# A change to a kernel

A Trainium2 kernel in Tile. Each change is traced through the code before it is run; then its result is given, and at the end why.

## The reference

~~~python
import numpy as np
import jax
import jax.numpy as jnp
def _softmax(x, axis=-1):
    return jax.nn.softmax(x, axis=axis)
def _gelu(x):
    return jax.nn.gelu(x, approximate=True)
def _silu(x):
    return jax.nn.silu(x)
def _sigmoid(x):
    return jax.nn.sigmoid(x)
def _layernorm(x, axis=-1, eps=1e-5):
    m = jnp.mean(x, axis=axis, keepdims=True)
    v = jnp.var(x, axis=axis, keepdims=True)
    return (x - m) / jnp.sqrt(v + eps)
def _scatter_add(tgt, idx, src, axis=0):
    return tgt.at[idx].add(src)
def _segment_sum(src, seg, n):
    return jax.ops.segment_sum(src, seg, n)
kernel_name = 'mk_adj_preln_d2_adj_512_f6270d'
def setup_inputs(seed: int = 0):
    np.random.seed(seed)
    _w = jnp.asarray
    def _rec_inputs():
        import jax
        import jax.numpy as jnp
        _gk = jax.random.key(seed)
        x = -0.0002928 + 1 * jax.random.normal(jax.random.fold_in(_gk, 1), (4096, 512), jnp.float32)
        _a = jax.random.bernoulli(jax.random.fold_in(_gk, 2), 0.00390625, (4096, 4096))
        _a = jnp.logical_or(_a, jnp.swapaxes(_a, -1, -2))
        _a = jnp.logical_or(_a, jnp.eye(4096, dtype=bool))
        _af = _a.astype(jnp.float32)
        _af = _af * jax.random.uniform(jax.random.fold_in(_gk, 3), (4096, 4096), jnp.float32, 0.05, 1)
        adj = _af
        return x, adj
    x, adj = _rec_inputs()
    def _L0_gnn_setup():
        import jax, jax.numpy as jnp
        import numpy as np
        N = 8192
        DIN = 512
        DOUT = 512
        key = jax.random.key(seed)
        k1, k2, k3 = jax.random.split(key, 3)
        x = jax.random.normal(k1, (N, DIN), dtype=jnp.float32)
        adj = jax.random.uniform(k2, (N, N), dtype=jnp.float32)
        W = jax.random.normal(k3, (DIN, DOUT), dtype=jnp.float32) * (1.0 / np.sqrt(DIN))
        b = jnp.zeros((DOUT,), dtype=jnp.float32)
        return {'x': x, 'adj': adj, 'W': W, 'b': b}
    _L0_gnn_all = _L0_gnn_setup()
    _L0_gnn_in = {k: v for k, v in _L0_gnn_all.items() if k in ('W', 'b', )}
    del _L0_gnn_all
    def _L1_gnn_setup():
        import jax, jax.numpy as jnp
        import numpy as np
        ALPHA = 0.2
        NEG_INF = -1000000000000.0
        key = jax.random.key(seed)
        k1, k2, k3, k4, k5 = jax.random.split(key, 5)
        N, F = (4096, 512)
        inp = jax.random.normal(k1, (N, F), dtype=jnp.float32)
        adj = jax.random.randint(k2, (N, N), 0, 2).astype(jnp.float32)
        W = jax.random.normal(k3, (F, F), dtype=jnp.float32) * (1.414 / np.sqrt(F))
        a = jax.random.normal(k4, (2 * F, 1), dtype=jnp.float32) * 0.05
        wtrans = jax.random.normal(k5, (2 * F, F), dtype=jnp.float32) * (1.414 / np.sqrt(1.5 * F))
        return {'inp': inp, 'adj': adj, 'W': W, 'a': a, 'wtrans': wtrans}
    _L1_gnn_all = _L1_gnn_setup()
    _L1_gnn_in = {k: v for k, v in _L1_gnn_all.items() if k in ('W', 'a', 'wtrans', )}
    del _L1_gnn_all
    return {
        "x": x,
        "adj": adj,
        "L0_gnn_W": _L0_gnn_in["W"],
        "L0_gnn_b": _L0_gnn_in["b"],
        "L1_gnn_W": _L1_gnn_in["W"],
        "L1_gnn_a": _L1_gnn_in["a"],
        "L1_gnn_wtrans": _L1_gnn_in["wtrans"],
    }
def reference(x, adj, L0_gnn_W, L0_gnn_b, L1_gnn_W, L1_gnn_a, L1_gnn_wtrans):
    import jax
    import jax.numpy as jnp
    def _L0_gnn_ref(x, adj, W, b):
        import jax, jax.numpy as jnp
        import numpy as np
        N = 8192
        DIN = 512
        DOUT = 512
        rowsum = adj.sum(axis=1)
        d_inv_sqrt = jnp.where(rowsum > 0, rowsum ** (-0.5), 0.0)
        normalized_adj = d_inv_sqrt[:, None] * adj * d_inv_sqrt[None, :]
        support = normalized_adj @ x
        out = support @ W + b
        return jax.nn.relu(out)
    def _L1_gnn_ref(inp, adj, W, a, wtrans):
        import jax, jax.numpy as jnp
        import numpy as np
        ALPHA = 0.2
        NEG_INF = -1000000000000.0
        F_out = W.shape[1]
        h = inp @ W
        Wh1 = h @ a[:F_out, :]
        Wh2 = h @ a[F_out:, :]
        e = jax.nn.leaky_relu(Wh1 + Wh2.T, ALPHA)
        mask = adj > 0
        attention = jax.nn.softmax(jnp.where(mask, e, NEG_INF), axis=1)
        negative_attention = -jax.nn.softmax(jnp.where(mask, -e, NEG_INF), axis=1)
        h_prime = attention @ inp
        h_prime_negative = negative_attention @ inp
        h_prime_double = jnp.concatenate([h_prime, h_prime_negative], axis=1)
        new_h_prime = h_prime_double @ wtrans
        return jax.nn.elu(new_h_prime)
    h = jnp.maximum(_layernorm(x, axis=-1), 0.0)
    x = x + _L0_gnn_ref(h, adj, L0_gnn_W, L0_gnn_b)
    h = jnp.maximum(_layernorm(x, axis=-1), 0.0)
    x = x + _L1_gnn_ref(h, adj, L1_gnn_W, L1_gnn_a, L1_gnn_wtrans)
    return x
~~~

## The kernel

This version passes the check below. Lines that stand in the diff are not repeated here, as marked.

~~~python
from contextlib import ExitStack
import concourse.bass as bass
import concourse.tile as tile
from concourse import bass_isa, mybir
from concourse._compat import with_exitstack
# ... lines 6 to 11 stand in the diff
PSUM = bass.MemoryType.PSUM
DRAM = bass.MemoryType.DRAM
P = 128
IB = 512
# ... lines 16 to 241 stand in the diff
        def make_rows(b):
            def tile_of(pool, tag):
                return pool.tile([P, IB], F32, tag=tag, name=f"{tag}_{b}")
            s_ps = bank(f"s_ps{b}")
            for it in range(NT):
                k = b * NT + it
                s_bc = small.tile([P, P], F32, tag="s_bc", name=f"s_bc{k}")
                nc.vector.tensor_scalar(s_bc, ones, s_all[:, k : k + 1], None, ALU.mult)
                nc.tensor.transpose(s_ps[:, it * P : (it + 1) * P], s_bc, ident)
            s = tile_of(tmp, "s")
            nc.scalar.copy(s, s_ps)
            top = [tile_of(tmp, f"top{g}") for g in range(2)]
            for g in range(2):
                nc.gpsimd.partition_all_reduce(
                    top[g], run_max[b][g], P, bass_isa.ReduceOp.max
                )
            a1, b1, a2, b2 = (tile_of(rows, n) for n in ("a1", "b1", "a2", "b2"))
            slope = a1
            nc.vector.tensor_scalar(
                slope, top[0], 0.5 * NEG, 1.0 - ALPHA, ALU.is_lt, ALU.mult
            )
            z = top[0]
            nc.vector.tensor_tensor(z, top[0], s, ALU.add)
            nc.vector.scalar_tensor_tensor(slope, slope, ALPHA, z, ALU.add, ALU.mult)
            nc.vector.tensor_tensor(z, z, slope, ALU.max)
            nc.vector.tensor_tensor(a1, s, z, ALU.subtract)
            nc.vector.scalar_tensor_tensor(b1, s, ALPHA, z, ALU.mult, ALU.subtract)
            z = top[1]
            nc.vector.tensor_tensor(z, s, top[1], ALU.subtract)
            nc.vector.scalar_tensor_tensor(z, z, ALPHA, z, ALU.mult, ALU.max)
            nc.vector.tensor_tensor(a2, z, s, ALU.subtract)
            nc.vector.scalar_tensor_tensor(b2, s, -ALPHA, z, ALU.mult, ALU.add)
            row[b] = ((a1, b1), (a2, b2))
        def weights_tile(b, g, j):
            a_row, b_row = row[b][g]
            p = p_pool.tile([P, IB], F32, tag="p", name=f"p{b}_{g}_{j}")
            bias = (t_all, nt_all)[g]
            nc.scalar.activation(p, a_row, AF.Identity, bias=bias[:, j : j + 1])
            nc.vector.scalar_tensor_tensor(
                p,
                b_row,
                t02_all[:, j : j + 1],
                p,
                (ALU.add, ALU.subtract)[g],
                (ALU.max, ALU.min)[g],
            )
            nc.vector.scalar_tensor_tensor(
                p, nm[b, j // 2][:, j % 2, :], NEG, p, ALU.mult, ALU.add
            )
            nc.scalar.activation(p, p, AF.Exp)
            return p
        def inverse_sums(b, g, total):
            cs = bank(f"cs{b}_{g}")
            for it in range(NT):
                nc.tensor.matmul(
                    cs[:, it : it + 1],
                    total[:, it * P : (it + 1) * P],
                    ones[:, 0:1],
                    start=True,
                    stop=True,
                )
            rl = small.tile([P, NT], F32, tag=f"rl{g}", name=f"rl{b}_{g}")
            nc.vector.reciprocal(rl, cs[:, 0:NT])
            if g:
                nc.vector.tensor_scalar(rl, rl, -1.0, None, ALU.mult)
            return rl
        def finish1(b, u, rl0, total1):
            rl = (rl0, inverse_sums(b, 1, total1))
            for it in range(NT):
                j = b * NT + it
                x1 = work.tile([P, F], F32, tag="x1", name=f"x1_{j}")
                nc.gpsimd.dma_start(out=x1, in_=x1_dram[j])
                pg = [bank(f"o1_{j}_{g}") for g in range(2)]
                for g in range(2):
                    for c in range(FC):
                        nc.tensor.matmul(
                            pg[g],
                            u[g][:, c, it * P : (it + 1) * P],
                            wt_sb[:, g * FC + c, :],
                            start=c == 0,
                            stop=c == FC - 1,
                        )
                y = work.tile([P, F], F32, tag="y", name=f"y1_{j}")
                nc.vector.tensor_scalar(y, pg[0], rl[0][:, it : it + 1], None, ALU.mult)
                nc.vector.scalar_tensor_tensor(
                    y, pg[1], rl[1][:, it : it + 1], y, ALU.mult, ALU.add
                )
                e = work.tile([P, F], F32, tag="e", name=f"e{j}")
                nc.vector.tensor_scalar(e, y, 0.0, None, ALU.min)
                nc.scalar.activation(e, e, AF.Exp)
# ... lines 332 to 337 stand in the diff
            u, total, rl0 = {}, {}, None
            for g in range(2):
                acc = [bank(f"u{b}_{g}_{c}") for c in range(FC)]
                total[g] = small.tile([P, IB], F32, tag=f"tot{g}", name=f"tot{b}_{g}", bufs=1)
                for j in range(NJ):
                    step = g * NJ + j
                    if b + 1 < NB:
                        if step % 3 == 0 and step // 3 < NP:
                            max_unit(b + 1, step // 3)
                        if step == 3 * NP + 2:
                            make_rows(b + 1)
                    if g == 0 and j == 3 and pending is not None:
                        finish1(*pending)
                    if g == 1 and j == 4:
                        rl0 = inverse_sums(b, 0, total[0])
                    p = weights_tile(b, g, j)
                    for c in range(FC):
                        nc.tensor.matmul(
                            acc[c],
                            inp[j][:, c * P : (c + 1) * P],
                            p,
                            start=j == 0,
                            stop=j == NJ - 1,
                        )
                    if j == 0:
                        nc.gpsimd.tensor_copy(total[g], p)
                    else:
                        nc.gpsimd.tensor_tensor(total[g], total[g], p, ALU.add)
                u[g] = u_pool.tile([P, FC, IB], F32, tag=f"u{g}", name=f"u_sb{b}_{g}")
                for c in range(FC):
                    if c % 2:
                        nc.vector.tensor_copy(u[g][:, c, :], acc[c])
                    else:
# ... lines 371 to 376 stand in the diff
    from concourse.bass_utils import run_bass_kernel_spmd
    n, f = x.shape
    arrays = {
        "in_x": x,
        "in_adj": adj,
        "in_adj_t": adj.T,
        "in_w0": L0_gnn_W,
        "in_b0": L0_gnn_b.reshape(1, f),
        "in_w1_t": L1_gnn_W.T,
        "in_a": L1_gnn_a.reshape(-1, P).T,
        "in_wtrans": L1_gnn_wtrans,
    }
    arrays = {k: np.ascontiguousarray(v) for k, v in arrays.items()}
    nc = bacc.Bacc("TRN2", target_bir_lowering=False, num_devices=1)
    args = [
        nc.dram_tensor(k, v.shape, mybir.dt.from_np(v.dtype), kind="ExternalInput").ap()
        for k, v in arrays.items()
    ]
    args.append(nc.dram_tensor("out", (n, f), F32, kind="ExternalOutput").ap())
    with tile.TileContext(nc) as tc:
        gcn_gat_kernel(tc, *args)
    r = run_bass_kernel_spmd(nc, [arrays], core_ids=[0])
    return r.results[0]["out"]
~~~

## The check

Each version is built for the chip and then run in the instruction-level simulator with its race detector on. The run must end, and the outputs must be finite and agree with the reference within bounds. A version can fail by a data race, a semaphore race, a deadlock, NaN or inf, wrong values, a read of memory that it has not written, or a refusal by the build. The simulator fills memory that was never written with NaN and refuses most reads of bytes that still belong to an earlier tile. Tile gives a tile its slot at its first write; tiles of one tag take their slots in the order in which the code first writes them, while other ready work may be reordered; a deadlock over slots is found when the kernel is built.

## Change 1, to the kernel above

~~~diff
--- before.py
+++ after.py
@@ -6,6 +6,9 @@
 from concourse.masks import make_identity
 F32 = mybir.dt.float32
 U8 = mybir.dt.uint8
+U16 = mybir.dt.uint16
+I32 = mybir.dt.int32
+BF16 = mybir.dt.bfloat16
 AF = mybir.ActivationFunctionType
 ALU = mybir.AluOpType
 AX = mybir.AxisListType
@@ -16,226 +19,69 @@
 EPS = 1e-5
 ALPHA = 0.2
 NEG = -1e12
+RB = 64
+WB = 16
+NQ = 4
+CAP = 480
+ROW_T = 512
+ROW_W = 516
+ROW = 548
+MAXS = 40.0
 TINY = 2.0**-110
-@with_exitstack
-def gcn_gat_kernel(
-    ctx: ExitStack,
-    tc: tile.TileContext,
-    x: bass.AP,
-    adj: bass.AP,
-    adj_t: bass.AP,
-    w0: bass.AP,
-    b0: bass.AP,
-    w1_t: bass.AP,
-    a_cols: bass.AP,
-    wtrans: bass.AP,
-    out: bass.AP,
+def dense_layer1(
+    tc, adj_t, wtrans, out, x1_dram, table, s_all, t_all, ident, ones, load_adj_t, bank
 ):
     nc = tc.nc
-    N, F = x.shape
-    NJ = N // P
+    N, F = out.shape
+    NJ, NB, NT, FC = N // P, N // IB, IB // P, F // P
     NP = NJ // 2
-    NB = N // IB
-    NT = IB // P
-    FC = F // P
-    RC = N // 4
-    const = ctx.enter_context(tc.tile_pool(name="const", bufs=1))
-    inp_pool = ctx.enter_context(tc.tile_pool(name="inp", bufs=1))
-    nm_even = ctx.enter_context(tc.tile_pool(name="nm_even", bufs=1))
-    ain = ctx.enter_context(tc.tile_pool(name="ain", bufs=4))
-    mrow = ctx.enter_context(tc.tile_pool(name="mrow", bufs=1))
-    qpool = ctx.enter_context(tc.tile_pool(name="q", bufs=2))
-    ps = ctx.enter_context(tc.tile_pool(name="ps", bufs=8, space=PSUM))
-    dram = ctx.enter_context(tc.tile_pool(name="dram", bufs=1, space=DRAM))
-    def bank(name):
-        return ps.tile([P, 512], F32, tag="ps", name=name)
-    ident = const.tile([P, P], F32, name="ident")
-    make_identity(nc, ident)
-    ones = const.tile([P, P], F32, name="ones")
-    nc.gpsimd.memset(ones, 1.0)
-    d_all = const.tile([P, NJ], F32, name="d_all")
-    s_all = const.tile([P, NJ], F32, name="s_all")
-    t_all = const.tile([P, NJ], F32, name="t_all")
-    nt_all = const.tile([P, NJ], F32, name="nt_all")
-    t02_all = const.tile([P, NJ], F32, name="t02_all")
-    inp = [inp_pool.tile([P, F], F32, tag=f"inp{j}", name=f"inp{j}") for j in range(NJ)]
-    x1_dram = [dram.tile([P, F], F32, tag=f"x1d{j}", name=f"x1d{j}") for j in range(NJ)]
+    QJ, QR = NJ // NQ, N // NQ + 1
     nm = {}
     run_max = {}
-    def load_adj_t(b, jp):
-        at = ain.tile([P, 2, IB], F32, tag="ain", name=f"at{b}_{jp}")
-        nc.sync.dma_start(
-            out=at,
-            in_=adj_t[jp * 2 * P : (jp + 1) * 2 * P, b * IB : (b + 1) * IB].rearrange(
-                "(c p) i -> p c i", p=P
-            ),
-        )
-        return at
-    def make_mask(pool, b, jp, at):
-        m = pool.tile([P, 2, IB], U8, tag=f"nm{jp}", name=f"nm{b}_{jp}")
-        nc.vector.tensor_scalar(m, at, 0.0, None, ALU.is_le)
-        nm[b, jp] = m
-    def fold_max(b, j):
-        m = nm[b, j // 2][:, j % 2, :]
-        if j == 0:
-            run_max[b] = [
-                mrow.tile([P, IB], F32, tag=f"run{g}", name=f"run{g}_{b}") for g in range(2)
-            ]
-        for g, bias in enumerate((t_all, nt_all)):
-            r = run_max[b][g]
-            q = r if j == 0 else qpool.tile([P, IB], F32, tag="q", name=f"q{b}_{j}_{g}")
-            nc.scalar.activation(q, m, AF.Identity, bias=bias[:, j : j + 1], scale=NEG)
-            if j:
-                nc.vector.tensor_tensor(r, r, q, ALU.max)
-    def rstd_of(pool, mv, extra, name):
-        v = pool.tile([P, 2], F32, tag="rv", name=f"rv{name}")
-        nc.vector.tensor_scalar(v[:, 0:1], mv[:, 1:2], EPS, None, ALU.add)
-        n = 1
-        if extra is not None:
-            nc.vector.tensor_scalar(v[:, 1:2], extra, TINY, None, ALU.max)
-            n = 2
-        r = pool.tile([P, 2], F32, tag="rr", name=f"rr{name}")
-        nc.vector.reciprocal(r[:, :n], v[:, :n])
-        nc.scalar.activation(r[:, :n], r[:, :n], AF.Sqrt)
-        return r
-    def mean_var(pool, xt, name):
-        st = pool.tile([P, 6], F32, tag="st", name=f"st{name}")
-        nc.vector.bn_stats(st, xt)
-        mv = pool.tile([P, 2], F32, tag="mv", name=f"mv{name}")
-        nc.vector.bn_aggr(mv, st)
-        return mv
-    with tc.tile_pool(name="hd", bufs=1) as hd_pool, tc.tile_pool(
-        name="w0", bufs=1
-    ) as w0_pool, tc.tile_pool(name="sup", bufs=1) as sup_pool, tc.tile_pool(
-        name="work0", bufs=2
-    ) as work, tc.tile_pool(name="small0", bufs=4) as small:
-        w0_sb = w0_pool.tile([P, FC, F], F32, name="w0_sb")
-        b_bc = w0_pool.tile([P, F], F32, name="b_bc")
-        wa_bc = [w0_pool.tile([P, F], F32, tag=f"wa{g}", name=f"wa{g}") for g in range(2)]
-        hd = {}
-        def load_weights():
-            nc.scalar.dma_start(out=w0_sb, in_=w0.rearrange("(c p) f -> p c f", p=P))
-            b_row = small.tile([1, F], F32, tag="b_row", name="b_row", bufs=1)
-            nc.scalar.dma_start(out=b_row, in_=b0)
-            nc.gpsimd.partition_broadcast(b_bc, b_row)
-            a_sb = small.tile([P, 2 * FC], F32, tag="a_sb", name="a_sb", bufs=1)
-            nc.scalar.dma_start(out=a_sb, in_=a_cols)
-            acc = [bank(f"wa_ps{g}") for g in range(2)]
-            for c in range(FC):
-                wt_c = work.tile([P, F], F32, tag="xt", name=f"w1t{c}")
-                nc.scalar.dma_start(out=wt_c, in_=w1_t[c * P : (c + 1) * P, :])
-                for g in range(2):
-                    a_bc = small.tile([P, P], F32, tag="a_bc", name=f"a_bc{g}_{c}", bufs=2)
-                    k = g * FC + c
-                    nc.vector.tensor_scalar(a_bc, ones, a_sb[:, k : k + 1], None, ALU.mult)
-                    nc.tensor.matmul(acc[g], a_bc, wt_c, start=c == 0, stop=c == FC - 1)
-            for g in range(2):
-                nc.scalar.copy(wa_bc[g], acc[g])
-        def prepare(j):
-            xt = work.tile([P, F], F32, tag="xt", name=f"xt{j}")
-            nc.scalar.dma_start(out=xt, in_=x[j * P : (j + 1) * P, :])
-            part = small.tile([P, 4], F32, tag="part", name=f"part{j}")
-            for c in range(4):
-                ar = ain.tile([P, RC], F32, tag="ain", name=f"ar{j}_{c}")
-                nc.sync.dma_start(
-                    out=ar, in_=adj[j * P : (j + 1) * P, c * RC : (c + 1) * RC]
-                )
-                if c % 2:
-                    nc.scalar.activation(ar, ar, AF.Identity, accum_out=part[:, c : c + 1])
-                else:
-                    nc.vector.tensor_reduce(part[:, c : c + 1], ar, AX.X, ALU.add)
-            rs = small.tile([P, 1], F32, tag="rs", name=f"rs{j}")
-            nc.vector.tensor_reduce(rs, part, AX.X, ALU.add)
-            mv = mean_var(small, xt, f"a{j}")
-            r = rstd_of(small, mv, rs, f"a{j}")
-            pos = small.tile([P, 1], F32, tag="pos", name=f"pos{j}")
-            nc.vector.tensor_scalar(pos, rs, 0.0, None, ALU.is_gt)
-            d = d_all[:, j : j + 1]
-            nc.vector.tensor_tensor(d, r[:, 1:2], pos, ALU.mult)
-            h = hd_pool.tile([P, F], F32, tag=f"hd{j}", name=f"hd{j}")
-            nc.vector.tensor_scalar(h, xt, mv[:, 0:1], r[:, 0:1], ALU.subtract, ALU.mult)
-            nc.vector.tensor_scalar(h, h, 0.0, d, ALU.max, ALU.mult)
-            hd[j] = h
-        def finish0(b, sup):
-            for it in range(NT):
-                j = b * NT + it
-                po = bank(f"o0_{j}")
-                for c in range(FC):
-                    nc.tensor.matmul(
-                        po,
-                        sup[:, c, it * P : (it + 1) * P],
-                        w0_sb[:, c, :],
-                        start=c == 0,
-                        stop=c == FC - 1,
-                    )
-                xt = work.tile([P, F], F32, tag="xt", name=f"xr{j}")
-                nc.gpsimd.dma_start(out=xt, in_=x[j * P : (j + 1) * P, :])
-                y = work.tile([P, F], F32, tag="y", name=f"y0_{j}")
-                nc.vector.scalar_tensor_tensor(
-                    y, po, d_all[:, j : j + 1], b_bc, ALU.mult, ALU.add
-                )
-                nc.vector.scalar_tensor_tensor(y, y, 0.0, xt, ALU.max, ALU.add)
-                nc.gpsimd.dma_start(out=x1_dram[j], in_=y)
-                mv = mean_var(small, y, f"b{j}")
-                r = rstd_of(small, mv, None, f"b{j}")
-                nc.vector.tensor_scalar(
-                    inp[j], y, mv[:, 0:1], r[:, 0:1], ALU.subtract, ALU.mult
-                )
-                nc.scalar.activation(inp[j], inp[j], AF.Relu)
-                for g, vec in enumerate((s_all, t_all)):
-                    prod = qpool.tile([P, F], F32, tag="q", name=f"prod{j}_{g}")
-                    nc.vector.tensor_tensor(prod, inp[j], wa_bc[g], ALU.mult)
-                    nc.vector.tensor_reduce(vec[:, j : j + 1], prod, AX.X, ALU.add)
-                tj = t_all[:, j : j + 1]
-                nc.vector.tensor_scalar(nt_all[:, j : j + 1], tj, -1.0, None, ALU.mult)
-                nc.vector.tensor_scalar(t02_all[:, j : j + 1], tj, ALPHA, None, ALU.mult)
-                fold_max(0, j)
-        pending = None
-        for b in range(NB):
-            acc = [bank(f"sup{b}_{c}") for c in range(FC)]
-            for jp in range(NP):
-                if b == 0:
-                    prepare(2 * jp)
-                    prepare(2 * jp + 1)
-                at = load_adj_t(b, jp)
-                if b == 0:
-                    make_mask(nm_even, b, jp, at)
-                for jj in range(2):
-                    j = 2 * jp + jj
-                    for c in range(FC):
-                        nc.tensor.matmul(
-                            acc[c],
-                            hd[j][:, c * P : (c + 1) * P],
-                            at[:, jj, :],
-                            start=j == 0,
-                            stop=j == NJ - 1,
-                        )
-                if b == 0 and jp == 1:
-                    load_weights()
-                if jp == 1 and pending is not None:
-                    finish0(*pending)
-            sup = sup_pool.tile([P, FC, IB], F32, tag="sup", name=f"sup_sb{b}")
-            for c in range(FC):
-                if c % 2:
-                    nc.vector.tensor_copy(sup[:, c, :], acc[c])
-                else:
-                    nc.scalar.copy(sup[:, c, :], acc[c])
-            pending = (b, sup)
-        finish0(*pending)
-    with tc.tile_pool(name="nm_odd", bufs=1) as nm_odd, tc.tile_pool(
-        name="wt", bufs=1
-    ) as wt_pool, tc.tile_pool(name="rows", bufs=2) as rows, tc.tile_pool(
-        name="tmp", bufs=1
-    ) as tmp, tc.tile_pool(name="p", bufs=6) as p_pool, tc.tile_pool(
-        name="u", bufs=1
-    ) as u_pool, tc.tile_pool(name="work1", bufs=2) as work, tc.tile_pool(
-        name="small1", bufs=2
-    ) as small:
+    with tc.tile_pool(name="inp", bufs=1) as inp_pool, tc.tile_pool(
+        name="nm_even", bufs=1
+    ) as nm_even, tc.tile_pool(name="nm_odd", bufs=1) as nm_odd, tc.tile_pool(
+        name="ain1", bufs=2
+    ) as ain, tc.tile_pool(name="mrow", bufs=1) as mrow, tc.tile_pool(
+        name="q", bufs=2
+    ) as qpool, tc.tile_pool(name="wt", bufs=1) as wt_pool, tc.tile_pool(
+        name="rows", bufs=1
+    ) as rows, tc.tile_pool(name="tmp", bufs=1) as tmp, tc.tile_pool(
+        name="p", bufs=3
+    ) as p_pool, tc.tile_pool(name="u", bufs=1) as u_pool, tc.tile_pool(
+        name="work1", bufs=1
+    ) as work, tc.tile_pool(name="small1", bufs=2) as small:
+        nt_all = small.tile([P, NJ], F32, tag="nt_all", name="nt_all", bufs=1)
+        nc.vector.tensor_scalar(nt_all, t_all, -1.0, None, ALU.mult)
+        t02_all = small.tile([P, NJ], F32, tag="t02_all", name="t02_all", bufs=1)
+        nc.vector.tensor_scalar(t02_all, t_all, ALPHA, None, ALU.mult)
+        inp = []
+        for j in range(NJ):
+            h = inp_pool.tile([P, F], F32, tag=f"inp{j}", name=f"inp{j}")
+            row = j // QJ * QR + j % QJ * P
+            nc.gpsimd.dma_start(out=h, in_=table[row : row + P, :F].bitcast(F32))
+            inp.append(h)
+        def make_mask(pool, b, jp, at):
+            m = pool.tile([P, 2, IB], U8, tag=f"nm{jp}", name=f"nm{b}_{jp}")
+            nc.vector.tensor_scalar(m, at, 0.0, None, ALU.is_le)
+            nm[b, jp] = m
+        def fold_max(b, j):
+            m = nm[b, j // 2][:, j % 2, :]
+            if j == 0:
+                run_max[b] = [
+                    mrow.tile([P, IB], F32, tag=f"run{g}", name=f"run{g}_{b}") for g in range(2)
+                ]
+            for g, bias in enumerate((t_all, nt_all)):
+                r = run_max[b][g]
+                q = r if j == 0 else qpool.tile([P, IB], F32, tag="q", name=f"q{b}_{j}_{g}")
+                nc.scalar.activation(q, m, AF.Identity, bias=bias[:, j : j + 1], scale=NEG)
+                if j:
+                    nc.vector.tensor_tensor(r, r, q, ALU.max)
         wt_sb = wt_pool.tile([P, 2 * FC, F], F32, name="wt_sb")
         nc.scalar.dma_start(out=wt_sb, in_=wtrans.rearrange("(c p) f -> p c f", p=P))
         row = {}
         def max_unit(b, jp):
-            at = load_adj_t(b, jp)
+            at = load_adj_t(ain, b, jp)
             make_mask(nm_odd if b % 2 else nm_even, b, jp, at)
             for jj in range(2):
                 fold_max(b, 2 * jp + jj)
@@ -332,6 +178,8 @@
                 nc.vector.scalar_tensor_tensor(y, y, 0.0, x1, ALU.max, ALU.add)
                 nc.vector.scalar_tensor_tensor(e, e, -1.0, y, ALU.add, ALU.add)
                 nc.gpsimd.dma_start(out=out[j * P : (j + 1) * P, :], in_=e)
+        for jp in range(NP):
+            max_unit(0, jp)
         make_rows(0)
         pending = None
         for b in range(NB):
@@ -371,6 +219,467 @@
                         nc.scalar.copy(u[g][:, c, :], acc[c])
             pending = (b, u, rl0, total[1])
         finish1(*pending)
+@with_exitstack
+def gcn_gat_kernel(
+    ctx: ExitStack,
+    tc: tile.TileContext,
+    x: bass.AP,
+    adj: bass.AP,
+    adj_t: bass.AP,
+    w0: bass.AP,
+    b0: bass.AP,
+    w1_t: bass.AP,
+    a_cols: bass.AP,
+    wtrans: bass.AP,
+    out: bass.AP,
+):
+    nc = tc.nc
+    N, F = x.shape
+    NJ = N // P
+    NP = NJ // 2
+    NB = N // IB
+    NT = IB // P
+    FC = F // P
+    RC = N // 4
+    NR = N // RB
+    NH = NR // 2
+    QN = N // NQ
+    QJ = NJ // NQ
+    QR = QN + 1
+    NK = NQ * CAP // P
+    WPR = RB // WB
+    RPT = NR // NQ
+    const = ctx.enter_context(tc.tile_pool(name="const", bufs=1))
+    ps = ctx.enter_context(tc.tile_pool(name="ps", bufs=8, space=PSUM))
+    dram = ctx.enter_context(tc.tile_pool(name="dram", bufs=1, space=DRAM))
+    def bank(name):
+        return ps.tile([P, 512], F32, tag="ps", name=name)
+    ident = const.tile([P, P], F32, name="ident")
+    make_identity(nc, ident)
+    ident16 = const.tile([P, P], BF16, name="ident16")
+    nc.vector.tensor_copy(ident16, ident)
+    ones = const.tile([P, P], F32, name="ones")
+    nc.gpsimd.memset(ones, 1.0)
+    d_all = const.tile([P, NJ], F32, name="d_all")
+    s_all = const.tile([P, NJ], F32, name="s_all")
+    t_all = const.tile([P, NJ], F32, name="t_all")
+    s_bc = const.tile([P, N], F32, name="s_bc")
+    wts = const.tile([P, WB], U16, name="wts")
+    for k in range(WB):
+        nc.gpsimd.memset(wts[:, k : k + 1], 1 << k)
+    base = const.tile([P, 1], F32, name="base")
+    for q in range(NQ):
+        nc.gpsimd.memset(base[q * NH : (q + 1) * NH, :], float(q * QR + QN))
+    sign = const.tile([P, 1], F32, name="sign")
+    nc.gpsimd.memset(sign[:RB, :], 1.0)
+    nc.gpsimd.memset(sign[RB:, :], -1.0)
+    keys1 = const.tile([P, QN], F32, name="keys1")
+    count = const.tile([P, 2], F32, name="count")
+    lst1 = const.tile([P, CAP], F32, name="lst1")
+    idx = [const.tile([P, NH, NK], I32, name=f"idx{g}") for g in range(2)]
+    x1_dram = [dram.tile([P, F], F32, tag=f"x1d{j}", name=f"x1d{j}") for j in range(NJ)]
+    table = [dram.tile([NQ * QR, ROW], I32, tag=f"table{g}", name=f"table{g}") for g in range(NQ)]
+    lst_dram = [dram.tile([NH, NQ, CAP], I32, tag=f"ld{g}", name=f"ld{g}") for g in range(2)]
+    def rows_of(g, q):
+        return table[g][q * QR : q * QR + QN, :].rearrange("(k p) c -> p k c", p=P)
+    def load_adj_t(pool, b, jp):
+        at = pool.tile([P, 2, IB], F32, tag="ain", name=f"at{b}_{jp}")
+        nc.sync.dma_start(
+            out=at,
+            in_=adj_t[jp * 2 * P : (jp + 1) * 2 * P, b * IB : (b + 1) * IB].rearrange(
+                "(c p) i -> p c i", p=P
+            ),
+        )
+        return at
+    def list_round(keys, lst, r):
+        top = lst[:, 8 * r : 8 * r + 8]
+        nc.vector.max(top, keys)
+        if r + 1 < CAP // 8:
+            nc.vector.match_replace(keys, top, keys, 0.0)
+    def finish_list(g, lst):
+        li = const.tile([P, CAP], I32, tag="li", name=f"li{g}", bufs=1)
+        nc.vector.tensor_scalar(li, lst, -1.0, base, ALU.mult, ALU.add)
+        for q in range(NQ):
+            nc.sync.dma_start(out=lst_dram[g][:, q, :], in_=li[q * NH : (q + 1) * NH, :])
+        nc.sync.dma_start(
+            out=idx[g], in_=lst_dram[g].rearrange("b q n -> b (q n)").rearrange("b (p k) -> p b k", k=NK)
+        )
+    def mean_var(pool, xt, name):
+        st = pool.tile([P, 6], F32, tag="st", name=f"st{name}")
+        nc.vector.bn_stats(st, xt)
+        mv = pool.tile([P, 2], F32, tag="mv", name=f"mv{name}")
+        nc.vector.bn_aggr(mv, st)
+        return mv
+    def rstd_of(pool, mv, extra, name):
+        v = pool.tile([P, 2], F32, tag="rv", name=f"rv{name}")
+        nc.vector.tensor_scalar(v[:, 0:1], mv[:, 1:2], EPS, None, ALU.add)
+        n = 1
+        if extra is not None:
+            nc.vector.tensor_scalar(v[:, 1:2], extra, TINY, None, ALU.max)
+            n = 2
+        r = pool.tile([P, 2], F32, tag="rr", name=f"rr{name}")
+        nc.vector.reciprocal(r[:, :n], v[:, :n])
+        nc.scalar.activation(r[:, :n], r[:, :n], AF.Sqrt)
+        return r
+    with tc.tile_pool(name="hd", bufs=1) as hd_pool, tc.tile_pool(
+        name="w0", bufs=1
+    ) as w0_pool, tc.tile_pool(name="ain", bufs=5) as ain, tc.tile_pool(
+        name="sup", bufs=1
+    ) as sup_pool, tc.tile_pool(name="bits", bufs=2) as bits_pool, tc.tile_pool(
+        name="work0", bufs=2
+    ) as work, tc.tile_pool(name="small0", bufs=4) as small, tc.tile_pool(
+        name="list", bufs=1
+    ) as list_pool:
+        rank = list_pool.tile([P, QN], F32, name="rank")
+        nc.gpsimd.iota(
+            rank, [[-1, QN]], base=QN, channel_multiplier=0, allow_small_or_imprecise_dtypes=True
+        )
+        flags = [list_pool.tile([P, QJ, NQ, NH], F32, name=f"flags{g}") for g in range(2)]
+        keys = [list_pool.tile([P, QN], F32, name="keys0"), keys1]
+        lst = [list_pool.tile([P, CAP], F32, name="lst0"), lst1]
+        w0_sb = w0_pool.tile([P, FC, F], F32, name="w0_sb")
+        b_bc = w0_pool.tile([P, F], F32, name="b_bc")
+        wa_bc = [w0_pool.tile([P, F], F32, tag=f"wa{g}", name=f"wa{g}") for g in range(2)]
+        zero = w0_pool.tile([NQ, ROW], I32, name="zero")
+        nc.gpsimd.memset(zero, 0)
+        for g in range(NQ):
+            nc.gpsimd.dma_start(
+                out=table[g].rearrange("(q r) c -> q r c", r=QR)[:, QN, :], in_=zero
+            )
+        hd = {}
+        words = {}
+        def make_keys(g):
+            kp = ps.tile([P, QN], BF16, tag="ps", name=f"kp{g}")
+            bits = list_pool.tile([P, QJ, NQ, NH], BF16, tag="flag16", name=f"flag16_{g}")
+            nc.vector.tensor_scalar(bits, flags[g], 0.0, None, ALU.is_gt)
+            for k in range(QJ):
+                nc.tensor.transpose(
+                    kp[:, k * P : (k + 1) * P], bits[:, k].rearrange("p q b -> p (q b)"), ident16
+                )
+            nc.vector.tensor_reduce(count[:, g : g + 1], kp, AX.X, ALU.add)
+            nc.vector.tensor_tensor(keys[g], kp, rank, ALU.mult)
+        def load_weights():
+            nc.scalar.dma_start(out=w0_sb, in_=w0.rearrange("(c p) f -> p c f", p=P))
+            b_row = small.tile([1, F], F32, tag="b_row", name="b_row", bufs=1)
+            nc.scalar.dma_start(out=b_row, in_=b0)
+            nc.gpsimd.partition_broadcast(b_bc, b_row)
+            a_sb = small.tile([P, 2 * FC], F32, tag="a_sb", name="a_sb", bufs=1)
+            nc.scalar.dma_start(out=a_sb, in_=a_cols)
+            acc = [bank(f"wa_ps{g}") for g in range(2)]
+            for c in range(FC):
+                wt_c = work.tile([P, F], F32, tag="xt", name=f"w1t{c}")
+                nc.scalar.dma_start(out=wt_c, in_=w1_t[c * P : (c + 1) * P, :])
+                for g in range(2):
+                    a_bc = small.tile([P, P], F32, tag="a_bc", name=f"a_bc{g}_{c}", bufs=2)
+                    k = g * FC + c
+                    nc.vector.tensor_scalar(a_bc, ones, a_sb[:, k : k + 1], None, ALU.mult)
+                    nc.tensor.matmul(acc[g], a_bc, wt_c, start=c == 0, stop=c == FC - 1)
+            for g in range(2):
+                nc.scalar.copy(wa_bc[g], acc[g])
+        def prepare(j):
+            xt = work.tile([P, F], F32, tag="xt", name=f"xt{j}")
+            nc.scalar.dma_start(out=xt, in_=x[j * P : (j + 1) * P, :])
+            part = small.tile([P, 4], F32, tag="part", name=f"part{j}")
+            for c in range(4):
+                ar = ain.tile([P, RC], F32, tag="ain", name=f"ar{j}_{c}")
+                nc.sync.dma_start(
+                    out=ar, in_=adj[j * P : (j + 1) * P, c * RC : (c + 1) * RC]
+                )
+                if c != 1:
+                    nc.scalar.activation(ar, ar, AF.Identity, accum_out=part[:, c : c + 1])
+                else:
+                    nc.vector.tensor_reduce(part[:, c : c + 1], ar, AX.X, ALU.add)
+            rs = small.tile([P, 1], F32, tag="rs", name=f"rs{j}")
+            nc.vector.tensor_reduce(rs, part, AX.X, ALU.add)
+            mv = mean_var(small, xt, f"a{j}")
+            r = rstd_of(small, mv, rs, f"a{j}")
+            pos = small.tile([P, 1], F32, tag="pos", name=f"pos{j}")
+            nc.vector.tensor_scalar(pos, rs, 0.0, None, ALU.is_gt)
+            d = d_all[:, j : j + 1]
+            nc.vector.tensor_tensor(d, r[:, 1:2], pos, ALU.mult)
+            h = hd_pool.tile([P, F], F32, tag=f"hd{j}", name=f"hd{j}")
+            nc.vector.tensor_scalar(h, xt, mv[:, 0:1], r[:, 0:1], ALU.subtract, ALU.mult)
+            nc.vector.tensor_scalar(h, h, 0.0, d, ALU.max, ALU.mult)
+            hd[j] = h
+        def pack(b, jp, at):
+            g, n = b // 2, IB // WB
+            if g not in words:
+                words[g] = bits_pool.tile([P, NJ, RPT * WPR], U16, tag="words", name=f"words{g}")
+            m = bits_pool.tile([P, 2 * n, WB], U16, tag="m", name=f"m{b}_{jp}")
+            nc.vector.scalar_tensor_tensor(
+                m,
+                at.rearrange("p c (w k) -> p (c w) k", k=WB),
+                0.0,
+                wts[:, :].unsqueeze(1).to_broadcast([P, 2 * n, WB]),
+                ALU.is_gt,
+                ALU.mult,
+            )
+            w = words[g][:, 2 * jp : 2 * jp + 2, (b % 2) * n : (b % 2 + 1) * n]
+            with nc.allow_low_precision("sums of different powers of two below 2**16 are exact"):
+                nc.vector.tensor_reduce(
+                    w, m.rearrange("p (c w) k -> p c w k", c=2), AX.X, ALU.add
+                )
+            q, k = 2 * jp // QJ, 2 * jp % QJ
+            half, r = b // (NB // 2), (b % (NB // 2)) * (IB // RB)
+            nc.vector.tensor_reduce(
+                flags[half][:, k : k + 2, q, r : r + IB // RB],
+                w.rearrange("p c (b w) -> p c b w", w=WPR),
+                AX.X,
+                ALU.max,
+            )
+            if b % 2 and k + 2 == QJ:
+                nc.gpsimd.dma_start(
+                    out=rows_of(g, q)[:, :, ROW_W : ROW_W + RPT * WPR // 2],
+                    in_=words[g][:, q * QJ : (q + 1) * QJ, :].bitcast(I32),
+                )
+        def finish0(b, sup):
+            for it in range(NT):
+                j = b * NT + it
+                po = bank(f"o0_{j}")
+                for c in range(FC):
+                    nc.tensor.matmul(
+                        po,
+                        sup[:, c, it * P : (it + 1) * P],
+                        w0_sb[:, c, :],
+                        start=c == 0,
+                        stop=c == FC - 1,
+                    )
+                xt = work.tile([P, F], F32, tag="xt", name=f"xr{j}")
+                nc.gpsimd.dma_start(out=xt, in_=x[j * P : (j + 1) * P, :])
+                y = work.tile([P, F], F32, tag="y", name=f"y0_{j}")
+                nc.vector.scalar_tensor_tensor(
+                    y, po, d_all[:, j : j + 1], b_bc, ALU.mult, ALU.add
+                )
+                nc.vector.scalar_tensor_tensor(y, y, 0.0, xt, ALU.max, ALU.add)
+                nc.gpsimd.dma_start(out=x1_dram[j], in_=y)
+                mv = mean_var(small, y, f"b{j}")
+                r = rstd_of(small, mv, None, f"b{j}")
+                h = work.tile([P, ROW_W], F32, tag="h", name=f"h{j}")
+                nc.gpsimd.memset(h[:, ROW_T + 1 :], 0.0)
+                nc.vector.tensor_scalar(
+                    h[:, :F], y, mv[:, 0:1], r[:, 0:1], ALU.subtract, ALU.mult
+                )
+                nc.scalar.activation(h[:, :F], h[:, :F], AF.Relu)
+                for g, vec in enumerate((s_all[:, j : j + 1], h[:, ROW_T : ROW_T + 1])):
+                    prod = work.tile([P, F], F32, tag="q", name=f"prod{j}_{g}")
+                    nc.vector.tensor_tensor(prod, h[:, :F], wa_bc[g], ALU.mult)
+                    nc.vector.tensor_reduce(vec, prod, AX.X, ALU.add)
+                nc.vector.tensor_copy(t_all[:, j : j + 1], h[:, ROW_T : ROW_T + 1])
+                q, k = j // QJ, j % QJ
+                for g in range(NQ):
+                    (nc.scalar, nc.gpsimd)[g % 2].dma_start(
+                        out=rows_of(g, q)[:, k, :ROW_W], in_=h.bitcast(I32)
+                    )
+            s_ps = bank(f"s_ps{b}")
+            for it in range(NT):
+                k = b * NT + it
+                sb = small.tile([P, P], F32, tag="sb", name=f"sb{k}", bufs=2)
+                nc.vector.tensor_scalar(sb, ones, s_all[:, k : k + 1], None, ALU.mult)
+                nc.tensor.transpose(s_ps[:, it * P : (it + 1) * P], sb, ident)
+            nc.scalar.copy(s_bc[:, b * IB : (b + 1) * IB], s_ps)
+        pending = None
+        rounds = CAP // 8
+        done = 0
+        for b in range(NB):
+            acc = [bank(f"sup{b}_{c}") for c in range(FC)]
+            for jp in range(NP):
+                if b == 0:
+                    prepare(2 * jp)
+                    prepare(2 * jp + 1)
+                at = load_adj_t(ain, b, jp)
+                for jj in range(2):
+                    j = 2 * jp + jj
+                    for c in range(FC):
+                        nc.tensor.matmul(
+                            acc[c],
+                            hd[j][:, c * P : (c + 1) * P],
+                            at[:, jj, :],
+                            start=j == 0,
+                            stop=j == NJ - 1,
+                        )
+                pack(b, jp, at)
+                if b == 0 and jp == 1:
+                    load_weights()
+                if jp == 1 and pending is not None:
+                    finish0(*pending)
+                if b == NB // 2 and jp == 2:
+                    make_keys(0)
+                if b > NB // 2 or (b == NB // 2 and jp > 2):
+                    for _ in range(2):
+                        if done < rounds:
+                            list_round(keys[0], lst[0], done)
+                            done += 1
+                            if done == rounds:
+                                finish_list(0, lst[0])
+            sup = sup_pool.tile([P, FC, IB], F32, tag="sup", name=f"sup_sb{b}")
+            for c in range(FC):
+                if c % 2:
+                    nc.vector.tensor_copy(sup[:, c, :], acc[c])
+                else:
+                    nc.scalar.copy(sup[:, c, :], acc[c])
+            pending = (b, sup)
+        make_keys(1)
+        finish0(*pending)
+        ok = small.tile([P, 5], F32, tag="ok", name="ok", bufs=1)
+        nc.vector.tensor_reduce(ok[:, 0:1], count, AX.X, ALU.max)
+        nc.vector.tensor_scalar(ok[:, 0:1], ok[:, 0:1], float(CAP), None, ALU.is_le)
+        nc.vector.tensor_reduce(ok[:, 1:2], d_all, AX.X, ALU.min)
+        nc.vector.tensor_scalar(ok[:, 1:2], ok[:, 1:2], 0.0, None, ALU.is_gt)
+        for g, vec in enumerate((s_all, t_all)):
+            sq = small.tile([P, NJ], F32, tag="sq", name=f"sq{g}", bufs=1)
+            nc.vector.tensor_tensor(sq, vec, vec, ALU.mult)
+            nc.vector.tensor_reduce(ok[:, 2 + g : 3 + g], sq, AX.X, ALU.max)
+            nc.vector.tensor_scalar(
+                ok[:, 2 + g : 3 + g], ok[:, 2 + g : 3 + g], MAXS * MAXS, None, ALU.is_le
+            )
+        nc.vector.tensor_reduce(ok[:, 4:5], ok[:, 0:4], AX.X, ALU.min)
+        ok_ps = bank("ok_ps")
+        nc.tensor.matmul(ok_ps[0:1, 0:1], ok[:, 4:5], ones[:, 0:1], start=True, stop=True)
+        verdict = const.tile([1, 1], I32, name="verdict")
+        nc.vector.tensor_copy(verdict, ok_ps[0:1, 0:1])
+    def sparse_layer1():
+        with tc.tile_pool(name="wt", bufs=1) as wt_pool, tc.tile_pool(
+            name="g", bufs=3
+        ) as g_pool, tc.tile_pool(name="p", bufs=2) as p_pool, tc.tile_pool(
+            name="tmp", bufs=2
+        ) as tmp, tc.tile_pool(name="ut", bufs=2) as ut_pool, tc.tile_pool(
+            name="work1", bufs=2
+        ) as work, tc.tile_pool(name="small1", bufs=2) as small:
+            wt_sb = wt_pool.tile([P, 2 * FC, F], F32, name="wt_sb")
+            nc.scalar.dma_start(out=wt_sb, in_=wtrans.rearrange("(c p) f -> p c f", p=P))
+            gath, wgt, us, uts = {}, {}, {}, {}
+            def gather(r):
+                gt = g_pool.tile([P, NK, ROW], I32, tag="g", name=f"g{r}")
+                for k in range(NK):
+                    nc.gpsimd.indirect_dma_start(
+                        out=gt[:, k, :],
+                        out_offset=None,
+                        in_=table[r // RPT],
+                        in_offset=bass.IndirectOffsetOnAxis(
+                            ap=idx[r // NH][:, r % NH, k : k + 1], axis=0
+                        ),
+                    )
+                gath[r] = gt
+            def weights(r):
+                gt = gath[r]
+                z = tmp.tile([P, NK, RB], F32, tag="z", name=f"z{r}")
+                nc.vector.tensor_tensor(
+                    z,
+                    gt[:, :, ROW_T : ROW_T + 1].bitcast(F32).to_broadcast([P, NK, RB]),
+                    s_bc[:, r * RB : (r + 1) * RB].unsqueeze(1).to_broadcast([P, NK, RB]),
+                    ALU.add,
+                )
+                nc.vector.scalar_tensor_tensor(z, z, ALPHA, z, ALU.mult, ALU.max)
+                m = tmp.tile([P, NK * WPR, WB], U16, tag="m1", name=f"m1_{r}")
+                w = gt[:, :, ROW_W:].bitcast(U16)[:, :, (r % RPT) * WPR : (r % RPT + 1) * WPR]
+                nc.vector.tensor_tensor(
+                    m.rearrange("p (k w) c -> p k w c", k=NK),
+                    w.unsqueeze(3).to_broadcast([P, NK, WPR, WB]),
+                    wts[:, :].unsqueeze(1).unsqueeze(1).to_broadcast([P, NK, WPR, WB]),
+                    ALU.bitwise_and,
+                )
+                p = p_pool.tile([P, NK, 2, RB], F32, tag="p", name=f"p{r}")
+                for g in range(2):
+                    e = tmp.tile([P, NK, RB], F32, tag="e", name=f"e{r}_{g}")
+                    nc.scalar.activation(e, z, AF.Exp, scale=(1.0, -1.0)[g])
+                    nc.vector.scalar_tensor_tensor(
+                        p[:, :, g, :],
+                        m.rearrange("p (k w) c -> p k (w c)", k=NK),
+                        0.0,
+                        e,
+                        ALU.is_gt,
+                        ALU.mult,
+                    )
+                total = small.tile([P, 2 * RB], F32, tag="total", name=f"total{r}")
+                nc.vector.tensor_reduce(total, p.rearrange("p k g c -> p (g c) k"), AX.X, ALU.add)
+                wgt[r] = (p, total)
+            def product(r):
+                p, total = wgt.pop(r)
+                gt = gath.pop(r)
+                u = bank(f"u{r}")
+                for k in range(NK):
+                    nc.tensor.matmul(
+                        u,
+                        p[:, k].rearrange("p g c -> p (g c)"),
+                        gt[:, k, :F].bitcast(F32),
+                        start=k == 0,
+                        stop=k == NK - 1,
+                    )
+                cs = bank(f"cs{r}")
+                nc.tensor.matmul(cs[:, 0:1], total, ones[:, 0:1], start=True, stop=True)
+                rl = small.tile([P, 1], F32, tag="rl", name=f"rl{r}")
+                nc.vector.reciprocal(rl, cs[:, 0:1])
+                nc.vector.tensor_tensor(rl, rl, sign, ALU.mult)
+                us[r] = work.tile([P, F], F32, tag="us", name=f"us{r}")
+                nc.scalar.activation(us[r], u, AF.Copy, scale=rl)
+            def turn(r):
+                if r % 2 == 0:
+                    uts[r // 2] = ut_pool.tile([P, 2, FC, P], F32, tag="ut", name=f"ut{r // 2}")
+                tp = ps.tile([P, FC, 2, RB], F32, tag="ps", name=f"tp{r}")
+                u = us.pop(r)
+                for c in range(FC):
+                    nc.tensor.transpose(
+                        tp[:, c].rearrange("p g i -> p (g i)"), u[:, c * P : (c + 1) * P], ident
+                    )
+                for g in range(2):
+                    nc.scalar.copy(
+                        uts[r // 2][:, g, :, (r % 2) * RB : (r % 2 + 1) * RB], tp[:, :, g, :]
+                    )
+            def finish1(j):
+                ut = uts.pop(j)
+                x1 = work.tile([P, F], F32, tag="x1", name=f"x1_{j}")
+                nc.sync.dma_start(out=x1, in_=x1_dram[j])
+                po = bank(f"o1_{j}")
+                for g in range(2):
+                    for c in range(FC):
+                        nc.tensor.matmul(
+                            po,
+                            ut[:, g, c, :],
+                            wt_sb[:, g * FC + c, :],
+                            start=g == 0 and c == 0,
+                            stop=g == 1 and c == FC - 1,
+                        )
+                e = work.tile([P, F], F32, tag="eo", name=f"eo{j}")
+                nc.vector.tensor_scalar(e, po, 0.0, None, ALU.min)
+                nc.scalar.activation(e, e, AF.Exp)
+                y = work.tile([P, F], F32, tag="y", name=f"y1_{j}")
+                nc.vector.scalar_tensor_tensor(y, po, 0.0, x1, ALU.max, ALU.add)
+                nc.vector.scalar_tensor_tensor(e, e, -1.0, y, ALU.add, ALU.add)
+                nc.sync.dma_start(out=out[j * P : (j + 1) * P, :], in_=e)
+            done = 0
+            gather(0)
+            gather(1)
+            weights(0)
+            for r in range(NR):
+                if r + 2 < NR:
+                    gather(r + 2)
+                if r + 1 < NR:
+                    weights(r + 1)
+                for _ in range(3):
+                    if done < CAP // 8:
+                        list_round(keys1, lst1, done)
+                        done += 1
+                        if done == CAP // 8:
+                            finish_list(1, lst1)
+                product(r)
+                if r:
+                    turn(r - 1)
+                    if r % 2 == 0:
+                        finish1(r // 2 - 1)
+            turn(NR - 1)
+            finish1(NJ - 1)
+    go = nc.values_load(
+        verdict[0:1, 0:1],
+        min_val=0,
+        max_val=P,
+        skip_runtime_bounds_check_because="a sum of 128 zeros and ones",
+    )
+    with tc.If(go == P) as branch:
+        sparse_layer1()
+    with branch.Else():
+        dense_layer1(
+            tc, adj_t, wtrans, out, x1_dram, table[0], s_all, t_all, ident, ones, load_adj_t, bank
+        )
 def kernel(x, adj, L0_gnn_W, L0_gnn_b, L1_gnn_W, L1_gnn_a, L1_gnn_wtrans):
     import numpy as np
     import concourse.bacc as bacc
~~~

### Trace

1. The hunks, in order.
- New dtypes and constants: RB=64, WB=16, NQ=4, CAP=480, ROW=548.
- The old second phase becomes `dense_layer1`. It reloads `inp` from `table`, has its own pools with fewer bufs (`rows` 1, `p` 3, `work1` 1), and runs `max_unit(0, jp)` up front.
- The first phase gains `pack`, `make_keys`, `list_round`, `finish_list`, four DRAM `table` tiles, `lst_dram`, `idx` and a `verdict`.
- New `sparse_layer1` gathers rows. `tc.If(go == P)` picks it, Else the dense path.

2. Numbers: NJ=32, NP=16, NB=8, NR=64, NH=32, QN=1024, QJ=8, QR=1025, NK=4·480/128=15, WPR=4, RPT=16.

3. `pack`. At b=0, jp=0, `at` [128,2,512] is viewed as [128,64,16], compared with 0 and multiplied by `wts`; `m` is U16 with values up to 32768. The add over 16 gives at most 65535, exact in fp32, and stands under `allow_low_precision`. `w` is `words[0][:, 0:2, 0:32]`. `flags[0][:, 0:2, 0, 0:8]` takes the max over 4 words. At b=7, jp=15: q=3, k=6, half=1, r=24, so the slice 24:32 fits NH=32. Both halves of `flags` are fully written before use. The words DMA fires for odd b with k=6, after all eight j of that q and both column halves. [128,8,64] U16 bitcasts to [128,8,32] I32 and fills columns 516:548.

4. `make_keys(0)` runs at b=4, jp=2, after b=3 closed half 0. `kp` is [128,1024] BF16, 2048 bytes, one bank; eight bf16 transposes write the input dtype, as the PSUM page of the Trainium skill allows. Each starts at an even column with unit step and even length. Row q*32+r, column k*128+p holds the flag. `keys` = flag × (1024 − column), nonzero wherever a flag is set.

5. Do the lists decode to the right rows? `li = base - key` = q·1025 + 1024 − 1024 + col = q·1025 + col. Exhausted entries are 0 and give q·1025+1024, which the `zero` DMA fills. 60 rounds × 8 = 480 entries; the rounds run 26 in b=4, 32 in b=5, and the last 2 in b=6, where `finish_list(0, lst[0])` runs. The largest index is 4099 of 4100 rows, so no gather is out of bounds.

6. What can overflow CAP? The off-diagonal mean is about 404 of 1024, spread about 16. A block's own diagonal quarter is near 64+378=442, spread 15, so one of 64 may exceed 480. That is covered: `count` holds the real number, `ALU.is_le` against CAP enters `ok`, the matmul with `ones` sums 128 partitions, and anything below 128 goes to Else. Both branches therefore must be right.

7. Is any table byte unwritten at a gather? `h` [128,516]: 0:512 by tensor_scalar and Relu, 512 by the reduce into `vec`, 513:516 by memset. It goes to all four tables at `rows_of(g, q)[:, k, :ROW_W]`; the words fill 516:548 of table g for all q. The zero rows are full. Tile tracks these DRAM tiles, so the `lst_dram` read after its four writes is ordered as well.

8. Sparse loop. r=0: gathers 0,1,2 are live in three `g` slots. weights(1) is written before product(0) releases `p` slot 0: two alive, bufs=2. List rounds at 3 per trip end at r=19, when idx[1] is filled; its first gather is r+2=32 at r=30. Last trip r=63: product(63), turn(62), then turn(63) and finish1(31). turn(r−1) followed by finish1(r//2−1) at even r sees both halves of `uts`.

9. Values. z = t_j + s_i, leaky by max(ALPHA·z, z). The word slice `(r % RPT) * WPR` matches the block; AND with `wts` gives the mask bit. `p` columns are (g c), so output rows 0:64 are positive and 64:128 negative, where `sign` is −1. Without max subtraction the exponent is at most 80 under MAXS=40; about 5e34 times 4096 stays below 3.4e38. The sums are positive for a row with a neighbour, and the self-loop guarantees one. tp[:, c, g, :] lands in ut[:, g, c], matching `wt_sb[:, g * FC + c, :]`.

10. Operands: the AND has at most three free dims, U16 throughout. PSUM tiles in this path are one bank each, with u, cs, tp and po sharing 8 slots and each consumed soon. GpSimd touches no PSUM.

11. Space, against about 208 KiB. `const`: 512+256+512+384+16384+96+4096+32+1920+3840+1920+32 = 29984. Phase one: 29984+65536+16528+20480+8192+12288+about 16450+5200+20352, about 195000. Sparse: 29984+16384+98640+15360+19200+8192+16384+1088=205232. Dense: inp 65536, masks 32768, ain1 8192, mrow 4096, q 4096, wt 16384, rows 8192, tmp 6144, p 6144, u 16384, work 6144, small 1024+4096+128+256=5504; sum 179584, with const 209568. It fits by about 3,300 bytes.

12. Does `rows` with bufs=1 deadlock in the dense path? make_rows(b+1) comes at step 50, g=1, j=18. a1 and b1 of b were last read at step 31: free. a2 and b2 of b are read until j=31, after the new first write in code. Those reads need only `p`, masks and PSUM, none of which wait for the new a2, so they go ahead as ready work and release the slot. `tmp` is held until then, and its next user is a whole b later. No cycle.

13. Other dense reductions: total[1] and u of b are read by finish1 at j=3 of the next b, before their next first writes. x1, y and e with one slot merely serialise. `inp` row starts (j//8·1025 + j%8·128) match `rows_of`. `nt_all` and `t02_all` are made from the complete `t_all`.

14. If `flags` without tags shared a slot, would it block? flags1 would wait for make_keys(0), which needs only half 0. For `flags`, either naming rule ends.

15. No fault is found. The riskiest new access is the indirect gather through `idx`; `base` and the zero row keep it in bounds and written. What remains is builder behaviour around the If, the indirect read from a DRAM tile and the thin dense margin. The forecast is a pass.

Verdict before the run: it passes the check (chance of passing: 72 in 100).

### Result

The version passed the check. It also gave the right result on a Trainium2 chip.

## Why change 1 passed

A near version produced NaN or inf:

~~~text
NonfiniteError: table0_138 has 1695 nan elements, 2.3646763392857144% of the runs that the gather moves
~~~

From that version to this one (the hunks that bear on the fault; 6 others are left out):

~~~diff
--- before.py
+++ after.py
@@ -25,6 +25,6 @@
 CAP = 480
 ROW_T = 512
-ROW_W = 528
-ROW = 560
+ROW_W = 516
+ROW = 548
 MAXS = 40.0
 TINY = 2.0**-110
@@ -279,5 +279,5 @@
     idx = [const.tile([P, NH, NK], I32, name=f"idx{g}") for g in range(2)]
     x1_dram = [dram.tile([P, F], F32, tag=f"x1d{j}", name=f"x1d{j}") for j in range(NJ)]
-    table = [dram.tile([NQ * QR, ROW], F32, tag=f"table{g}", name=f"table{g}") for g in range(NQ)]
+    table = [dram.tile([NQ * QR, ROW], I32, tag=f"table{g}", name=f"table{g}") for g in range(NQ)]
     lst_dram = [dram.tile([NH, NQ, CAP], I32, tag=f"ld{g}", name=f"ld{g}") for g in range(2)]
     def rows_of(g, q):
@@ -455,5 +455,6 @@
                 mv = mean_var(small, y, f"b{j}")
                 r = rstd_of(small, mv, None, f"b{j}")
-                h = work.tile([P, ROW_T + 1], F32, tag="h", name=f"h{j}")
+                h = work.tile([P, ROW_W], F32, tag="h", name=f"h{j}")
+                nc.gpsimd.memset(h[:, ROW_T + 1 :], 0.0)
                 nc.vector.tensor_scalar(
                     h[:, :F], y, mv[:, 0:1], r[:, 0:1], ALU.subtract, ALU.mult
@@ -468,5 +469,5 @@
                 for g in range(NQ):
                     (nc.scalar, nc.gpsimd)[g % 2].dma_start(
-                        out=rows_of(g, q)[:, k, : ROW_T + 1], in_=h
+                        out=rows_of(g, q)[:, k, :ROW_W], in_=h.bitcast(I32)
                     )
             s_ps = bank(f"s_ps{b}")
~~~

It could most easily have broken in the gather. Each `indirect_dma_start` moves whole rows of `ROW` columns, so every column must have a writer, including those no compute line uses.

Here `h` is [P, 516]. Columns 0:512 come from the normalise and Relu, 512 from the reduce into `vec`, and 513:516 from `nc.gpsimd.memset(h[:, ROW_T + 1 :], 0.0)`. The DMA to `rows_of(g, q)[:, k, :ROW_W]` carries all 516, and the words fill 516:548.

The near version wrote `: ROW_T + 1`, columns 0:513, and put the words at 528, leaving 513:528 unwritten: 15 columns. One gather moves 128 × 560 = 71680 elements, and 1695/71680 is the printed 2.36468 %. 1695 = 113 × 15, so likely 113 gathered rows were ordinary and 15 were the fully written zero row.

The deciding rule is the check's: unwritten memory holds NaN. The message shows it is applied to a gather's source. The count is explained without any NaN from packed words read as floats. Making `table` I32 removes that reading as well; I32 alone without the fill is not run. The printed compute lines never read the gap, so harm on a chip is unlikely (not run).

The trace in hindsight. The forecast was right. Step 7 decided it: it lists the writers of columns 0:512, 512, 513:516 and 516:548, and the one for the padding after column 512 is what the near version lacked. Step 15 is false where it says `base` and the zero row "keep it in bounds and written": no printed hunk touches either, and the near version still gathered 1695 NaN elements; the memset of `h` and the `:ROW_W` store keep the ordinary rows written. The terms of step 11 add up to its totals 29984, 205232 and 209568, with about 3,300 bytes spare; its sparse total leaves out the padding of each `g` slot from 32880 to 32896 bytes, which makes it 205280 and still fits.

The pass settles the doubts about builder behaviour around the If, the read from a DRAM tile and the dense margin. The near version's message comes from a gather, which only the sparse branch issues, so its `verdict` was 128; no printed hunk changes the verdict code, so the passing run likely took the sparse branch too, and the values of the dense branch (steps 12 and 13) are then built but not run.

To carry over. When a change gathers whole rows from a DRAM table assembled by several DMAs, add up the column ranges each DMA writes against the row width, padding included, even where no compute line reads the padding.
